# A change to a kernel

A Trainium2 kernel in raw Bass. Each change is traced through the code before it is run; then its result is given, and at the end why.

## The inputs

The reference program's inputs, by name, type and shape:

~~~text
x: float32 [3125, 256]
src: int32 [50000]
dst: int32 [50000]
edge_weight: float32 [50000]
L0_gnn_weight: float32 [256, 256]
L0_ffn_gate_w: float32 [256, 16]
L0_ffn_gate_b: float32 [16]
L0_ffn_w1: float32 [16, 256, 512]
L0_ffn_b1: float32 [16, 512]
L0_ffn_w2: float32 [16, 512, 256]
L0_ffn_b2: float32 [16, 256]
L0_ffn_gamma: float32 [256]
L0_ffn_beta: float32 [256]
L1_gnn_weight: float32 [512, 256]
L1_gnn_bias: float32 [256]
L1_ffn_Wg: float32 [256, 8]
L1_ffn_bg: float32 [8]
L1_ffn_W1: float32 [8, 256, 512]
L1_ffn_b1: float32 [8, 512]
L1_ffn_W2: float32 [8, 512, 256]
L1_ffn_b2: float32 [8, 256]
L2_gnn_Wq: float32 [2, 256, 256]
L2_gnn_Wk: float32 [2, 256, 256]
L2_gnn_Wv: float32 [2, 256, 256]
L2_gnn_Wo: float32 [2, 256, 256]
L2_gnn_ln_g: float32 [2, 256]
L2_gnn_ln_b: float32 [2, 256]
L2_gnn_w1: float32 [256, 1024]
L2_gnn_b1: float32 [1024]
L2_gnn_w2: float32 [1024, 256]
L2_gnn_b2: float32 [256]
L2_ffn_gate_w: float32 [256, 8]
L2_ffn_gate_b: float32 [8]
L2_ffn_W1: float32 [8, 256, 512]
L2_ffn_b1: float32 [8, 512]
L2_ffn_W2: float32 [8, 512, 256]
L2_ffn_b2: float32 [8, 256]
L3_gnn_W_in: float32 [256, 256]
L3_gnn_b_in: float32 [256]
L3_gnn_W1: float32 [3, 256, 256]
L3_gnn_b1: float32 [3, 256]
L3_gnn_g1: float32 [3, 256]
L3_gnn_be1: float32 [3, 256]
L3_gnn_W2: float32 [3, 256, 256]
L3_gnn_b2: float32 [3, 256]
L3_gnn_g_out: float32 [3, 256]
L3_gnn_b_out: float32 [3, 256]
L3_ffn_router_w: float32 [32, 256]
L3_ffn_router_b: float32 [32]
L3_ffn_W1: float32 [32, 256, 64]
L3_ffn_b1: float32 [32, 64]
L3_ffn_W2: float32 [32, 64, 256]
L3_ffn_b2: float32 [32, 256]
~~~

## The kernel

This version passes the check below. Parts that the changes do not touch are left out, as marked.

~~~python
import concourse.bass as bass
from concourse import mybir
from contextlib import ExitStack, contextmanager
FP = mybir.dt.float32
BF = mybir.dt.bfloat16
I32 = mybir.dt.int32
U32 = mybir.dt.uint32
ALU = mybir.AluOpType
ACT = mybir.ActivationFunctionType
AX = mybir.AxisListType
P = 128
D = 256
KD = D // P
NODES = 3125
NT = (NODES + P - 1) // P
NPAD = NT * P
LAST = NODES - (NT - 1) * P
EDGES = 50000
COLS = -(-EDGES // (P * 8)) * 8
# ... lines 20 to 22 left out
EU = 16
# ... lines 24 to 26 left out
CHUNKS = -(-((P * COLS + NT * (P - 1)) // P) // EU) * EU
SPAN_S = 2 * P
NS = -(-NPAD // SPAN_S)
BINS = NS * NT
STRIP = NT * SPAN_S
PAIR = 2 * NT
PAIRS = -(-NS // 2)
PIECES = -(-((P * COLS + BINS * (P - 1)) // P) // 8) * 8
HEADS = 8
DH = D // HEADS
EPS = 1e-5
BIG = float(2.0 ** 99)
SPARE = 1 + 2 * NPAD
BLOCKS = P // HEADS
WAVES = CHUNKS // BLOCKS
SPAN = WAVES * P
# ... lines 43 to 48 stand in the diff
    for i in range(unroll):
        step(i, i, 0)
    if n // unroll > 1:
        with eng.Fori(1, n // unroll) as k:
# ... lines 53 to 61 left out
def wait_staged(pool, sem, count, passed):
# ... lines 63 to 66 left out
    def link(ins):
        n[0] += 1
        ins.then_inc(sem, 1)
        eng.wait_ge(sem, n[0])
    return link
class Stage:
    def __init__(self, nc, stack):
        self.nc, self.stack, self.sems = nc, stack, []
    def sem(self, name):
        self.sems.append(self.nc.alloc_semaphore(f"{name}_{self.nc.next_id()}"))
        return self.sems[-1]
    def sb(self, name, shape, dt=FP):
        return self.stack.enter_context(self.nc.sbuf_tensor(f"{name}_{self.nc.next_id()}", shape, dt))
# ... lines 80 to 82 left out
        st = Stage(nc, stack)
# ... lines 84 to 89 left out
        self.chunks = Chunks(st)
        self.idx = st.sb(name + "_idx", [P, CHUNKS], I32)
        self.pay = st.sb(name + "_pay", [P, CHUNKS * 3])
class Routing:
    def __init__(self, st, picks, experts, weighted):
        self.chunks = token_chunks(picks, experts)
        self.bin = st.sb("bin", [1, self.chunks], I32)
        self.idx = st.sb("idx", [P, self.chunks], I32)
        self.home = st.sb("home", [P, self.chunks], I32)
# ... lines 99 to 106 stand in the diff
        self.ident = st.sb("ident", [P, P])
        self.ident_bf = st.sb("ident_bf", [P, P], BF)
        self.ones = st.sb("ones", [P, P])
        self.before = st.sb("before", [P, P])
        self.banks = st.stack.enter_context(nc.psum_tensor("banks", [P, 8 * 512], FP))
        self.ps = [self.banks[:, i * 512:(i + 1) * 512] for i in range(8)]
        self.table = nc.dram_tensor("table", (NPAD, D), FP, kind="Internal").ap()
        self.pairs = nc.dram_tensor("pairs", (NPAD, 2 * D), FP, kind="Internal").ap()
        self.spill = nc.dram_tensor("spill", (CHUNKS // GS, P, GS * D), FP, kind="Internal").ap()
# ... lines 116 to 122 stand in the diff
        self.piece_end = st.sb("piece_end", [1, PAIR * PAIRS], I32)
def tile_of(buf, t, width=D):
    return buf[:, bass.ds(t * width, width)]
def tile_rows(table, t):
    return table[bass.ds(t * P, P), :]
def make_constants(nc, K):
    with stage(nc) as st:
        ii = st.sb("ii", [P, PIECES], I32)
        made, ready, chain = st.sem("made"), st.sem("ready"), st.sem("chain")
        with nc.Block() as block:
            @block.gpsimd
            def _(pool):
                nc.gpsimd.iota(ii[:, :], pattern=[[1, PIECES]], base=0, channel_multiplier=0).then_inc(made, 1)
                nc.gpsimd.memset(K.ident[:, :], 0.0).then_inc(chain, 1)
# ... lines 137 to 147 left out
def load_nodes(nc, K, x, beside):
    with stage(nc) as st:
        zeroed, loaded = st.sem("zeroed"), st.sem("loaded")
# ... lines 151 to 175 left out
    G, rc, base = (st.sb(x, [parts, bins]) for x in ("G", "rc", "base"))
# ... lines 177 to 179 left out
            st.sb("past", [bins, slots]))
# ... lines 181 to 184 left out
def bin_starts(nc, K, dve, link, total, cols, bufs, rows, counted):
    S, G, rc, ci, ni, nf, ce, start, base = bufs
    V = nc.vector
# ... lines 188 to 201 left out
def chunk_bins(nc, K, dve, link, ce, ends, past, compared, chunk_bin):
# ... lines 203 to 214 left out
def place(nc, K, total, picks, parts, bins, cols, slots, chunk_bin):
    with stage(nc) as st:
        S = st.sb("S", [parts, bins * cols])
        T = st.sb("T", [parts, bins * cols]) if len(picks) > 1 else S
        st_bufs, base, ce, ends, past = start_buffers(st, S, parts, bins, slots)
        pos = st.sb("pos", [parts, cols])
        posi = st.sb("posi", [parts, cols], I32)
        lane = st.sb("lane", [parts, cols], I32)
        chunk = st.sb("chunk", [parts, cols], I32)
        S3 = S[:, :].rearrange("p (b c) -> p b c", c=cols)
        T3 = T[:, :].rearrange("p (b c) -> p b c", c=cols)
        chain, rows, counted = st.sem("chain"), st.sem("rows_counted"), st.sem("all_counted")
        compared = [st.sem("compared"), st.sem("binned")]
        with nc.Block() as block:
            @block.tensor
            def _(pe):
                pe.wait_ge(rows, 1)
                count_products(nc, K, st_bufs, parts, bins).then_inc(counted, 1)
                count_bins(nc, K, pe, past, compared)
            @block.vector
            def _(dve):
                link = linker(dve, chain)
                V = nc.vector
                bin_starts(nc, K, dve, link, total, cols, st_bufs, rows, counted)
                link(V.tensor_scalar(base[:, :], base[:, :], -1.0, None, ALU.add))
                for mask, lanes, chunks in picks:
                    m3 = mask.rearrange("p (b c) -> p b c", c=cols)
                    for b in range(bins):
                        last = V.scalar_tensor_tensor(T3[:, b, :], S3[:, b, :], base[:, b:b + 1], m3[:, b, :],
                                                      ALU.add, ALU.mult)
                    link(last)
                    link(V.tensor_reduce(pos[:, :], T3.rearrange("p b c -> p c b"), AX.X, ALU.add))
                    link(V.tensor_copy(posi[:, :], pos[:, :]))
                    V.tensor_scalar(lane[:, :], posi[:, :], P - 1, None, ALU.bitwise_and)
                    link(V.tensor_scalar(chunk[:, :], posi[:, :], 7, None, ALU.logical_shift_right))
                    V.tensor_copy(lanes, lane[:, :])
                    link(V.tensor_copy(chunks, chunk[:, :]))
                chunk_bins(nc, K, dve, link, ce, ends, past, compared, chunk_bin)
class Scatter:
    def __init__(self, nc, st, table, row, pay):
        self.nc, self.table, self.row, self.pay, self.words = nc, table, row, pay, table.shape[1]
        self.landed = [st.sem(f"landed{h}") for h in range(4)]
        self.next, self.sent = 0, [0] * 4
    def columns(self, pool, count, ready=None):
        W = self.words
# ... lines 260 to 275 left out
    n, chunks = lane.shape[1], home.shape[1]
# ... lines 277 to 280 left out
        at = st.sb("at", [P, n, chunks])
        row, second, own, spare = (st.sb(x, [P, chunks]) for x in ("row", "second", "own", "spare"))
        own_i = st.sb("own_i", [P, chunks], I32)
        chain, numbered = st.sem("chain"), st.sem("numbered")
        made, placed, done = (st.sem(x) for x in ("made", "placed", "done"))
# ... lines 286 to 320 left out
class Digits:
    def __init__(self, nc, K, st, L):
        self.L, self.J = L, P // L
        self.same, self.prior, self.less = (st.sb(x, [P, P]) for x in ("same", "prior", "less"))
        self.late = st.sb("late", [P, 4, P], BF)
        self.one = st.sb("one", [P, L])
    def fill(self, nc, K, link):
        V, L, J = nc.vector, self.L, self.J
        three = lambda x: x[:, :].rearrange("p (j l) -> p j l", l=L)
# ... lines 330 to 335 left out
class PieceStarts:
    def __init__(self, st, N):
        self.ci, self.ni = (st.sb(x, [P, N], I32) for x in ("ci", "ni"))
        self.nf, self.upto, self.sums, self.ends = (st.sb(x, [P, N]) for x in ("nf", "upto", "sums", "ends"))
        self.summed, self.lowered = st.sem("summed"), st.sem("lowered")
    def tensor(self, nc, K, pe, digits):
        L, N = digits.L, self.nf.shape[1]
# ... lines 343 to 347 left out
        V = nc.vector
# ... lines 349 to 361 left out
        self.all, self.pair = st.sb("all", [P, N]), st.sb("pair", [P, NT])
        self.sums = st.sb("sums", [P, N])
# ... lines 364 to 373 left out
        V = nc.vector
# ... lines 375 to 390 left out
def rank(nc, K, digits, low, high, N, starts, row, slots, beside):
# ... lines 392 to 398 left out
    digit_iota, nought = K.ps[7][:, 0:WIDEST], K.ps[7][:, WIDEST:WIDEST + 1]
    fills = -(-NB // BF5)
    with stage(nc) as st:
# ... lines 402 to 404 left out
        counts = places[:, :, :, :].rearrange("p b d n -> p (b d n)")[:, 0:N * NB]
# ... lines 406 to 448 left out
            S = st2.sb("S", [P, N * NB])
# ... lines 450 to 503 left out
        with stage(nc) as st3:
# ... lines 505 to 510 left out
                st3.sem(x) for x in ("turned", "copied", "paired", "masked", "muted", "looked", "picked", "reduced", "chain",
                                     "ready"))
# ... lines 513 to 515 left out
            with nc.Block() as block:
# ... lines 517 to 520 left out
                def _(pe):
                    for i in range(UNITS + 2):
# ... lines 523 to 543 left out
                        if 0 <= i - 2 < UNITS:
# ... lines 545 to 548 left out
                            for u in range(UNIT):
                                b, h = divmod(u, J)
                                bank = K.ps[6 + h][:, b * 2 * N:(b + 1) * 2 * N]
# ... lines 552 to 607 left out
def number_pieces(nc, K, ends, beside):
    half = PIECES // 2
    with stage(nc) as st:
        past = st.sb("past", [PAIR, PAIRS, PIECES], BF)
# ... lines 612 to 614 left out
        compared, summed, chain, ended, moved = (st.sem(x) for x in ("compared", "summed", "chain", "ended", "moved"))
        with nc.Block() as block:
# ... lines 617 to 635 left out
            def _(dve):
                link = linker(dve, chain)
                V = nc.vector
                V.tensor_scalar(end_i[:, :], ends[0:PAIR, :], 1.0, None, ALU.add).then_inc(ended, 1)
# ... lines 640 to 647 left out
                link(last)
                link(V.tensor_copy(K.piece_bin[:, :], bins[:, :]))
def number_chunks(nc, K, ends, beside):
# ... lines 651 to 657 stand in the diff
        with nc.Block() as block:
            @block.gpsimd
            def _(pool):
                beside(pool)
            @block.sync
            def _(sp):
                sp.wait_ge(numbered, 1)
                sp.dma_start(K.chunk_table, to.all[:, :]).then_inc(kept, 16)
                sp.wait_ge(kept, 16)
# ... lines 667 to 670 left out
            def _(dve):
                link = linker(dve, chain)
                link(nc.vector.memset(fresh[:, :], 1.0))
                chunk_bins(nc, K, dve, link, ends, flat, past, compared, to.bin)
# ... lines 675 to 682 stand in the diff
class Rows:
    def __init__(self, st, name):
        self.pay = st.sb(name + "_pay", [P, COLS * 3])
        self.row = st.sb(name + "_row", [P, COLS], I32)
LOW = 64
HIGH = NPAD // LOW
def load_keys(nc, K, src, dst, weight, of_bin, of_node, bins, nodes, digits):
    with stage(nc) as st:
# ... lines 691 to 695 left out
        tables = ((K.bin_table, (-1.0, -1.0, 0.0)), (K.dst_table, (0.0, -1.0, -1.0)))
# ... lines 697 to 746 left out
def read_table(nc, table, out, chunk_table=None, chunks=None):
# ... lines 748 to 756 left out
def place_edges(nc, K, src, dst, weight, bins, nodes, scatter):
# ... lines 758 to 762 left out
    with stage(nc) as st:
# ... lines 764 to 766 left out
        pieces, chunks = PieceStarts(st, PAIRS), NodeStarts(st, HIGH)
# ... lines 768 to 791 left out
def build_adjacency(nc, K):
    QUADS = PIECES // 4
    RQ = 3
# ... lines 795 to 798 left out
        zeros = st.sb("zeros", [P, 512])
        lanes = st.sb("lanes", [P, RQ, 4, P])
        spans = st.sb("spans", [P, RQ, 4, SPAN_S])
        strips = st.sb("strips", [P, HELD * SPAN_S])
        cleared, placed, summed, evacuated, copied = (
            st.sem(x) for x in ("cleared", "placed", "summed", "evacuated", "copied"))
        stored = [st.sem(f"stored{h}") for h in range(2)]
        banks = -(-(BINS + 1) // 2)
# ... lines 807 to 875 left out
class Ring:
    R, SLICE = 5, 5
    def __init__(self, nc, K, st):
        self.K, self.slices, self.groups = K, NT // self.SLICE, -(-NS // 2)
# ... lines 880 to 894 left out
def spmm(nc, K, x, out, ring, beside=None):
    R, SLICE, GROUPS, slices = ring.R, ring.SLICE, ring.groups, ring.slices
    with stage(nc) as st:
        used, kept = st.sem("used"), st.sem("kept")
# ... lines 899 to 945 left out
def layer_norm(nc, K, src, dst, affine=None, residual=False, beside=None, ahead=None, landed=None):
# ... lines 947 to 954 left out
        passed = [st.sem(f"passed{m}") for m in range(2)]
# ... lines 956 to 1008 left out
def dense(nc, K, sources, weights, bias, outs, norm=None, ahead=None):
    width = sum(o[0] for o in outs)
    nsrc = len(sources)
    tables = [o for o in outs if o[1] in ("table", "both")]
# ... lines 1013 to 1021 left out
        staged, turned, copied, summed, written = (st.sem(n) for n in ("staged", "turned", "copied", "summed", "written"))
# ... lines 1023 to 1030 left out
        stat, chain, var_ok, root, scaled, normed, kept = (
            st.sem(x) for x in ("stat", "chain", "var_ok", "root", "scaled", "normed", "kept"))
# ... lines 1033 to 1052 left out
                        tab, src = (target, ring[:, j, n, 0:wd]) if kind == "table" else (target[1], tile_of(target[0], t, wd))
# ... lines 1054 to 1154 left out
                            to = ring[:, j, n, 0:wd] if kind == "table" else tile_of(target if kind == "sb" else target[0], t, wd)
# ... lines 1156 to 1171 left out
        loaded, tilted, copied, summed, written = (st.sem(x) for x in ("loaded", "tilted", "copied", "summed", "written"))
# ... lines 1173 to 1234 left out
        self.experts, self.hid, _ = w2.shape
# ... lines 1236 to 1246 left out
    experts, _, hid = w1.shape
# ... lines 1248 to 1251 left out
    R = 4
    LAG = 5
# ... lines 1254 to 1257 left out
        rows = st.sb("rows", [P, R, D])
# ... lines 1259 to 1262 left out
        gathered = [st.sem(f"gathered{j}") for j in range(R)]
        stored = [st.sem(f"stored{j}") for j in range(R)]
        spread, cleared = st.sem("spread"), st.sem("cleared")
        biased, turned, copied, hidden, acted, summed, written = (
            st.sem(x) for x in ("biased", "turned", "copied", "hidden", "acted", "summed", "written"))
# ... lines 1268 to 1370 left out
def combine(nc, K, picks, weights, first, dst, relu=False):
    G = 5
    with stage(nc) as st:
        rows = st.sb("rows", [P, 2 * picks, G, D])
# ... lines 1375 to 1406 left out
def route(nc, K, r, gate, experts, picks, mode, ahead):
    gate_w, gate_b = gate
    with stage(nc) as big:
# ... lines 1410 to 1412 left out
        lane, chunk = big.sb("lane", [P, picks * NT]), big.sb("chunk", [P, picks * NT])
# ... lines 1414 to 1417 left out
        with stage(nc) as st:
            top = st.sb("top", [P, NT * 8])
            at = st.sb("at", [P, NT * 8], U32)
# ... lines 1421 to 1423 left out
            chain, asked, answered, numbered = (st.sem(x) for x in ("chain", "asked", "answered", "numbered"))
# ... lines 1425 to 1477 left out
        part = [slice(p * NT, (p + 1) * NT) for p in range(picks)]
# ... lines 1479 to 1481 left out
def moe(nc, K, gate, w1, b1, w2, b2, picks, mode, func, relu_out=False, after=None):
    experts = w1.shape[0]
    with stage(nc) as st:
# ... lines 1485 to 1490 left out
        else:
            combine(nc, K, picks, r.weights, K.xn, K.agg)
            layer_norm(nc, K, K.agg, K.agg, affine=after, residual=True)
def one_hot(nc, edges, K, hot, i):
# ... lines 1495 to 1512 stand in the diff
        vals = st.sb("vals", [P, VALS, GS * D])
        hot = st.sb("hot", [P, HOTS, GS, P])
        hotT = st.sb("hotT", [P, 2, GS * P])
        prod = st.sb("prod", [P, 2, GS * D])
        msg = [buf[:, 0:GS * W].rearrange("p (q d) -> p q d", d=DH + 1) for buf in K.spare]
        scores = st.sb("scores", [P, 2, P])
# ... lines 1519 to 1525 stand in the diff
        after = st.sb("after", [HEADS, B + 1])
        past = st.sb("past", [HEADS, 2, B])
# ... lines 1528 to 1550 stand in the diff
                gather_rows(nc, pool, edges, K.pairs, rows, idxr, gathered, staged, passed, product, spilled, GS)
            @block.sync
            def _(sp):
                n = RING // GS
                for i in range(S + BEHIND):
                    if i < S:
                        j = i % n
                        sp.wait_ge(gathered[j], 16 * GS * (i // n + 1))
                        sp.dma_start(K.spill[i, :, :].rearrange("p (c d) -> p c d", d=D),
                                     rows[:, GS * j:GS * (j + 1), D:2 * D]).then_inc(spilled[j], 16)
                    g = i - BEHIND
                    if g >= 0:
                        sp.wait_ge(spilled[g % n], 16 * (g // n + 1))
                        if g >= VALS:
                            sp.wait_ge(weighed, g - VALS + 1)
                        sp.dma_start(vals[:, g % VALS, :], K.spill[g, :, :]).then_inc(loaded[g % VALS], 16)
            @block.vector
# ... lines 1568 to 1580 stand in the diff
                                    ALU.mult).then_inc(weighed, 1)
                def peaks_of_rows(v):
                    dve.wait_ge(flipped, v + 1)
                    V.tensor_tensor_scan(peak[:, 0:P], G.reset[:, v, 0:P], flat, -BIG, ALU.add, ALU.max)
                    link(V.tensor_tensor_scan(peak[:, P:2 * P][:, ::-1], G.reset[:, v, 1:P + 1][:, ::-1], flat[:, ::-1],
                                              -BIG, ALU.add, ALU.max))
                    V.tensor_tensor(ends[:, :, :], G.of_block[:, :].unsqueeze(1).broadcast_to([P, 2, B]),
                                    peak[:, P - 1:P + 1].unsqueeze(2).broadcast_to([P, 2, B]), ALU.mult).then_inc(ended, 1)
                def carry(v):
                    a = v * B
                    dve.wait_ge(moved, v + 1)
                    V.tensor_tensor_scan(before[:, a + 1:a + B + 1], G.through_f[:, a:a + B], small[:, 0:B],
                                         before[:, a:a + 1], ALU.add, ALU.max)
                    link(V.tensor_tensor_scan(after[:, 0:B][:, ::-1], G.through_r[:, a:a + B][:, ::-1],
                                              small[:, B:2 * B][:, ::-1], -BIG, ALU.add, ALU.max))
                    V.tensor_tensor(past[:, 0, :], before[:, a:a + B], G.joint[:, a:a + B], ALU.add)
                    if v:
                        V.tensor_scalar(risen[:, :], after[:, 0:1], before[:, a:a + 1], before[:, a:a + 1], ALU.max,
                                        ALU.subtract)
                    V.tensor_tensor(past[:, 1, :], after[:, 1:B + 1], G.joint[:, a + 1:a + B + 1], ALU.add).then_inc(carried, 1)
                def shift(v):
                    dve.wait_ge(spread, v + 1)
                    link(V.tensor_tensor(ends[:, :, :], spans.rearrange("p (w b) -> p w b", b=B),
                                         G.of_block[:, :].unsqueeze(1).broadcast_to([P, 2, B]), ALU.mult))
                    if v:
                        V.tensor_scalar(head_hot[:, :], K.iota[0:HEADS, 0:P], G.lane[:, v:v + 1], None, ALU.is_equal)
                    link(V.tensor_reduce(into[:, :], ends[:, :, :], AX.X, ALU.add))
                    link(V.tensor_tensor_scan(peak[:, 0:P], G.reset[:, v, 0:P], flat, into[:, 0:1], ALU.add, ALU.max))
                    if v:
                        dve.wait_ge(faded, v)
                        V.scalar_tensor_tensor(head_fade[:, :], K.ident[0:HEADS, 0:HEADS], fade[:, 0:1],
                                               K.ident[0:HEADS, 0:HEADS], ALU.mult, ALU.subtract).then_inc(framed, 1)
                    link(V.tensor_tensor_scan(peak[:, P:2 * P][:, ::-1], G.reset[:, v, 1:P + 1][:, ::-1],
                                              peak[:, 0:P][:, ::-1], into[:, 1:2], ALU.add, ALU.max))
                    V.tensor_tensor(over[:, :], flat, peak[:, P:2 * P], ALU.subtract).then_inc(shifted, 1)
# ... lines 1616 to 1796 stand in the diff
        turned = st.sem("turned")
        with nc.Block() as block:
            @block.tensor
            def _(pe):
                for g, group in enumerate(groups):
# ... lines 1802 to 1804 left out
                    last.then_inc(turned, 1)
            def copies(parity, wait, copy):
                for g, group in enumerate(groups):
                    if g % 2 == parity:
                        wait(turned, g + 1)
# ... lines 1810 to 1824 left out
        self.of_headT = st.sb("of_headT", [HEADS, P])
# ... lines 1826 to 1829 left out
def find_segments(nc, K, edges, G):
    B = BLOCKS
    C = CHUNKS
    with stage(nc) as st:
# ... lines 1834 to 1843 left out
        with nc.Block() as block:
# ... lines 1845 to 1859 left out
            def _(dve):
                link = linker(dve, chain)
                V = nc.vector
                ident = K.ident[:, :]
# ... lines 1864 to 1888 left out
        at = t * SPAN_S + t % 2 * P
# ... lines 1890 to 1899 left out
        fetched, raised, kept = st.sem("fetched"), st.sem("raised"), st.sem("kept")
        loaded, staged, biased, turned, copied, hidden, acted, summed, added = (
            st.sem(x) for x in ("loaded", "staged", "biased", "turned", "copied", "hidden", "acted", "summed", "added"))
# ... lines 1903 to 1990 left out
        self.weights = st.sb("weights", [P, 2, layers, KD, D])
        self.columns = st.sb("columns", [P, 2, 3, layers, KD])
        self.stats = st.sb("stats", [P, KD, FEATURE_GROUPS * 6])
        self.scale, self.shift = st.sb("scale", [P, KD]), st.sb("shift", [P, KD])
# ... lines 1995 to 2008 left out
        mv, rstd, tmp, scale = (st.sb(x, shape) for x, shape in (("mv", [P, KD, 2]), ("rstd", [P, KD]), ("tmp", [P, KD]),
                                                                 ("scale", [P, KD])))
        ready, summed, written, measured, chain, asked, root = (
            st.sem(x) for x in ("ready", "summed", "written", "measured", "chain", "asked", "root"))
# ... lines 2013 to 2078 left out
        normed, turned, written = (st.sem(x) for x in ("normed", "turned", "written"))
# ... lines 2080 to 2123 left out
        spmm(nc, K, K.xn, K.agg, ring, beside=beside[0])
# ... lines 2125 to 2128 left out
        layer_norm(nc, K, K.x, K.xn, ahead=ring.ahead)
        spmm(nc, K, K.xn, K.agg, ring, beside=beside[1])
# ... lines 2131 to 2133 left out
    acc = K.room
# ... lines 2135 to 2138 left out
        G = Segments(st)
# ... lines 2140 to 2180 left out
        st.stack.enter_context(nc.allow_non_contiguous_dma(reason="short rows of biases and of the L3 router"))
        K = Core(nc, st)
# ... lines 2183 to 2226 left out
~~~

## The check

Each version is built for the chip and then run in the instruction-level simulator with its race detector on. The run must end, and the outputs must be finite and agree with the reference within bounds. A version can fail by a data race, a semaphore race, a deadlock, NaN or inf, wrong values, a read of memory that it has not written, or a refusal by the build. The simulator fills memory that was never written with NaN and refuses most reads of bytes that still belong to an earlier tile. The race detector takes semaphore waits and drains, with what follows from them, as order. Queue order serves between TensorE's matmuls and transposes, except in the row-tile case below; on another engine it does not order a compute instruction's write after an earlier compute instruction's read, whatever the distance. It also counts as data races, when nothing orders them, two engines on one PSUM bank and 32-partition quadrant, reads included; two matmuls from different row tiles of one tiling mode into one bank and quadrant; and two Pool instructions in which different Q7 cores both read or both write the same 16 partitions, the cores being counted from each operand's start partition. A wait on an engine's compute instruction covers its earlier compute instructions. Most reads of SBUF or PSUM bytes last written under another tensor's name are refused, padding included.

## Change 1, to the kernel above

~~~diff
--- before.py
+++ after.py
@@ -43,6 +43,7 @@
 RUNS = 4
 GS = 4
 WIDE = HEADS * (DH + 1)
+SUMS = 3
 def token_chunks(picks, experts):
     return (picks * NPAD + experts * (P - 1)) // P
 def steps(eng, n, unroll, lag, step):
@@ -99,8 +100,8 @@
         self.weights = [st.sb(f"weight{p}", [P, NT]) for p in range(picks)] if weighted else None
 class Chunks:
     def __init__(self, st):
-        self.all = st.sb("chunks", [1, 2 * CHUNKS + 1], I32)
-        self.bin, self.bank = self.all[:, 0:CHUNKS], self.all[:, CHUNKS:2 * CHUNKS + 1]
+        self.all = st.sb("chunks", [1, 4 * CHUNKS], I32)
+        self.bin, self.bank, self.next, self.ended = (self.all[:, n * CHUNKS:(n + 1) * CHUNKS] for n in range(4))
 class Core:
     def __init__(self, nc, st):
         self.iota = st.sb("iota", [P, PIECES])
@@ -116,7 +117,7 @@
         self.home_rows = nc.dram_tensor("home_rows", (SPARE + token_chunks(2, 16) * P, D), FP, kind="Internal").ap()
         self.bin_table = nc.dram_tensor("bin_table", (PIECES * P, 3), FP, kind="Internal").ap()
         self.adjacency = nc.dram_tensor("adjacency", (NS, P, STRIP), FP, kind="Internal").ap()
-        self.chunk_table = nc.dram_tensor("chunk_table", (1, 2 * CHUNKS + 1), I32, kind="Internal").ap()
+        self.chunk_table = nc.dram_tensor("chunk_table", (1, 4 * CHUNKS), I32, kind="Internal").ap()
         self.parked = nc.dram_tensor("parked", (P, NT * D), FP, kind="Internal").ap()
         self.dst_table = nc.dram_tensor("dst_table", (CHUNKS * P, 3), FP, kind="Internal").ap()
         self.piece_bin = st.sb("piece_bin", [1, PIECES], I32)
@@ -651,7 +652,8 @@
     with stage(nc) as st:
         flat, past = st.sb("flat", [NT, NT + 1]), st.sb("past", [NT, CHUNKS])
         fresh, nth = st.sb("fresh", [1, CHUNKS + 1]), st.sb("nth", [1, CHUNKS + 1])
-        nth_i = st.sb("nth_i", [1, CHUNKS + 1], I32)
+        third_i = st.sb("third_i", [1, CHUNKS + 1], I32)
+        third, turn_of, other = (st.sb(x, [1, CHUNKS + 1]) for x in ("third", "turn_of", "other"))
         to = Chunks(st)
         chain, numbered, kept = st.sem("chain"), st.sem("numbered"), st.sem("kept")
         compared = [st.sem("compared"), st.sem("binned")]
@@ -675,8 +677,18 @@
                 link(nc.vector.tensor_copy(nth[:, 0:CHUNKS], K.ps[2][0:1, 0:CHUNKS]))
                 link(nc.vector.tensor_tensor(fresh[:, 1:CHUNKS], nth[:, 1:CHUNKS], nth[:, 0:CHUNKS - 1], ALU.not_equal))
                 link(nc.vector.tensor_tensor_scan(nth[:, :], fresh[:, :], fresh[:, :], 0.0, ALU.add, ALU.max))
-                link(nc.vector.tensor_copy(nth_i[:, :], nth[:, :]))
-                nc.vector.tensor_scalar(to.bank, nth_i[:, :], 1, None, ALU.bitwise_and).then_inc(numbered, 1)
+                link(nc.vector.tensor_scalar(third_i[:, :], nth[:, :], 171.0, None, ALU.mult))
+                link(nc.vector.tensor_scalar(third_i[:, :], third_i[:, :], 9, None, ALU.logical_shift_right))
+                link(nc.vector.tensor_copy(third[:, :], third_i[:, :]))
+                link(nc.vector.scalar_tensor_tensor(turn_of[:, :], third[:, :], -float(SUMS), nth[:, :], ALU.mult, ALU.add))
+                nc.vector.tensor_scalar(to.bank, turn_of[:, 0:CHUNKS], float(8 - SUMS), 512.0, ALU.add, ALU.mult)
+                link(nc.vector.tensor_scalar(third[:, :], turn_of[:, :], float(SUMS - 1), -float(SUMS), ALU.is_ge, ALU.mult))
+                link(nc.vector.tensor_tensor(other[:, :], turn_of[:, :], third[:, :], ALU.add))
+                nc.vector.tensor_scalar(to.next, other[:, 0:CHUNKS], float(9 - SUMS), 512.0, ALU.add, ALU.mult)
+                link(nc.vector.tensor_scalar(third[:, :], turn_of[:, :], 0.0, float(SUMS), ALU.is_equal, ALU.mult))
+                link(nc.vector.tensor_tensor(other[:, :], turn_of[:, :], third[:, :], ALU.add))
+                last = nc.vector.tensor_scalar(to.ended, other[:, 1:CHUNKS + 1], float(7 - SUMS), 512.0, ALU.add, ALU.mult)
+                last.then_inc(numbered, 1)
 class Keys:
     def __init__(self, st, name):
         self.low, self.high = st.sb(name + "_low", [P, COLS]), st.sb(name + "_high", [P, COLS])
@@ -1495,18 +1507,18 @@
     at = edges.pay[:, bass.ds(i * (3 * GS), 3 * GS)].rearrange("p (c w) -> p c w", w=3)[:, :, 1]
     return nc.vector.tensor_tensor(hot, K.iota[:, 0:P].unsqueeze(1).broadcast_to([P, GS, P]),
                                    at.unsqueeze(2).broadcast_to([P, GS, P]), ALU.is_equal)
-LAG = 8
+LAG = 9
 RING = 16
-HOTS = 10
+HOTS = 11
 MSGS = 2
 VALS = 3
-BEHIND = 5
+BEHIND = 6
 def attention(nc, K, edges, G, q, acc):
     S = CHUNKS // GS
     GW = BLOCKS // GS
     B = BLOCKS
     W = WIDE
-    BIN, BANK = edges.chunks.bin, edges.chunks.bank
+    BIN, BANK, NEXT, ENDED = edges.chunks.bin, edges.chunks.bank, edges.chunks.next, edges.chunks.ended
     with stage(nc) as st:
         idxr = st.sb("idxr", [P, 2 * RING], I32)
         rows = st.sb("rows", [P, RING, 2 * D])
@@ -1519,7 +1531,7 @@
         weights = st.sb("weights", [P, 2, P])
         peak = st.sb("peak", [P, 2 * P])
         over = st.sb("over", [P, P])
-        zeros = st.sb("zeros", [P, W])
+        nought = st.sb("nought", [1, P + W], BF)
         ends = st.sb("ends", [P, 2, B])
         into = st.sb("into", [P, 2])
         before = st.sb("before", [HEADS, CHUNKS + 1])
@@ -1528,23 +1540,33 @@
         risen, fade = st.sb("risen", [HEADS, 1]), st.sb("fade", [HEADS, 1])
         head_hot, head_fade = st.sb("head_hot", [HEADS, P]), st.sb("head_fade", [HEADS, HEADS])
         lowered = st.sb("lowered", [P, HEADS])
-        turns = K.ps[0]
-        misc = K.ps[5]
+        turns, misc = K.ps[0], K.ps[4]
         flat, spans, scale = misc[:, 0:P], misc[:, P:P + 2 * B], misc[:, P + 2 * B:P + 2 * B + HEADS]
         small = misc[0:HEADS, P + 2 * B + HEADS:P + 4 * B + HEADS]
         gathered = [st.sem(f"gathered{j}") for j in range(RING // GS)]
         spilled = [st.sem(f"spilled{j}") for j in range(RING // GS)]
         loaded = [st.sem(f"loaded{j}") for j in range(VALS)]
-        staged, passed, onehot, turned, copied, queried, product, scored = (
-            st.sem(x) for x in ("staged", "passed", "onehot", "turned", "copied", "queried", "product", "scored"))
+        staged, passed, onehot, turned, copied, queried, halved, product, scored = (
+            st.sem(x) for x in ("staged", "passed", "onehot", "turned", "copied", "queried", "halved", "product", "scored"))
         flipped, chain, ended, moved, carried, spread, faded, framed, shifted, raised, returned, weighted = (
             st.sem(x) for x in ("flipped", "chain", "ended", "moved", "carried", "spread", "faded", "framed", "shifted",
                                 "raised", "returned", "weighted"))
-        scaled, read, rescaled, weighed, slotted, cleared, summed, kept, zeroed = (
-            st.sem(x) for x in ("scaled", "read", "rescaled", "weighed", "slotted", "cleared", "summed", "kept", "zeroed"))
+        scaled, read, rescaled, weighed, slotted, cleared, summed, kept = (
+            st.sem(x) for x in ("scaled", "read", "rescaled", "weighed", "slotted", "cleared", "summed", "kept"))
+        def queries(c, hh):
+            return K.ps[1 + (2 * c + hh) % 3]
         def full(i):
             v = (i - 1) // GW - 1
             return v if (i - 1) % GW == 0 and 0 <= v < WAVES else None
+        def tables(engine, what, g):
+            least, most, why = what
+            _, values = nc.values_load_multi_w_load_instructions(
+                least[0:1, GS * g:GS * (g + 1)], [engine], min_val=most[0], max_val=most[1],
+                skip_runtime_bounds_check_because=why)
+            return values
+        tiles = (BIN, (0, NT - 1), "chunk_bins counts the tiles that end before a chunk, of all but the last")
+        sums, clears, full_sums = ((table, ((8 - SUMS) * 512, 7 * 512), "number_chunks writes the start of one of the banks of sums")
+                                   for table in (BANK, NEXT, ENDED))
         with nc.Block() as block:
             @block.gpsimd
             def _(pool):
@@ -1568,13 +1590,34 @@
             def _(dve):
                 V = nc.vector
                 link = linker(dve, chain)
+                def place(i):
+                    if i >= HOTS:
+                        dve.wait_ge(summed, GS * (i - HOTS + 1))
+                    one_hot(nc, edges, K, hot[:, i % HOTS, :, :], i).then_inc(onehot, 1)
+                def multiply(c):
+                    j = c % (RING // GS)
+                    dve.wait_ge(queried, c + 1)
+                    dve.wait_ge(gathered[j], 16 * GS * (c // (RING // GS) + 1))
+                    if c >= 2:
+                        dve.wait_ge(scored, c - 1)
+                    for hh in range(2):
+                        V.tensor_tensor(
+                            prod[:, c % 2, hh * 2 * D:(hh + 1) * 2 * D].rearrange("p (c d) -> p c d", d=D),
+                            queries(c, hh)[:, 0:2 * D].rearrange("p (c d) -> p c d", d=D),
+                            rows[:, GS * j + 2 * hh:GS * j + 2 * hh + 2, 0:D], ALU.mult).then_inc(product if hh else halved, 1)
+                def score(c):
+                    v, at = c // GW, c % GW * GS * HEADS
+                    dve.wait_ge(product, c + 1)
+                    if v >= 2 and at == 0:
+                        dve.wait_ge(flipped, v - 1)
+                    V.tensor_reduce(scores[:, v % 2, at:at + GS * HEADS],
+                                    prod[:, c % 2, :].rearrange("p (h d) -> p h d", d=DH), AX.X, ALU.add).then_inc(scored, 1)
                 def weigh(g):
-                    v = g // GW
+                    v, at = g // GW, g % GW * GS * HEADS
                     if g >= MSGS:
                         dve.wait_ge(summed, GS * (g - MSGS + 1))
                     dve.wait_ge(loaded[g % VALS], 16 * (g // VALS + 1))
                     dve.wait_ge(weighted, v + 1)
-                    at = g % GW * GS * HEADS
                     V.tensor_tensor(msg[g % MSGS][:, :, 0:DH],
                                     vals[:, g % VALS, :].rearrange("p (q d) -> p q d", d=DH),
                                     weights[:, v % 2, at:at + GS * HEADS].unsqueeze(2).broadcast_to([P, GS * HEADS, DH]),
@@ -1616,181 +1659,159 @@
                 def lower(v):
                     dve.wait_ge(scaled, v)
                     V.tensor_scalar(lowered[:, :], scale, 1.0, None, ALU.add).then_inc(read, 1)
-                def rescale(v):
-                    k = v * B
-                    b = dve.value_load(BANK[0:1, k:k + 1], min_val=0, max_val=1)
+                def rescale(v, start):
                     dve.wait_ge(read, v)
-                    dve.wait_ge(summed, k)
-                    dve.wait_ge(zeroed, k - 1)
-                    bank = K.banks[:, bass.ds(b * 512 + 6 * 512, W)].rearrange("p (h d) -> p h d", d=DH + 1)
+                    dve.wait_ge(summed, v * B)
+                    bank = K.banks[:, bass.ds(start, W)].rearrange("p (h d) -> p h d", d=DH + 1)
                     V.tensor_tensor(bank, bank, lowered[:, :].unsqueeze(2).broadcast_to([P, HEADS, DH + 1]),
                                     ALU.mult).then_inc(rescaled, 1)
-                V.memset(zeros[:, :], 0.0)
+                V.memset(nought[:, :], 0.0)
                 V.memset(before[:, 0:1], -BIG)
                 V.memset(after[:, B:B + 1], -BIG)
-                V.memset(K.banks[:, 6 * 512:8 * 512], 0.0)
+                V.memset(K.banks[:, (8 - SUMS) * 512:8 * 512], 0.0).then_inc(cleared, 1)
+                place(0)
                 V.memset(acc[:, :], 0.0).then_inc(cleared, 1)
-                dve.wait_ge(cleared, 1)
                 for i in range(S + LAG):
-                    last, done = full(i - 1), full(i - 2)
-                    if i < S:
-                        if i >= 2:
-                            dve.wait_ge(turned, i - 1)
-                        if i >= HOTS:
-                            dve.wait_ge(summed, GS * (i - HOTS + 1))
-                        one_hot(nc, edges, K, hot[:, i % HOTS, :, :], i).then_inc(onehot, 1)
-                    if i >= LAG:
-                        weigh(i - LAG)
-                    if done:
-                        lower(done)
-                    if last is not None:
-                        peaks_of_rows(last)
-                    c = i - 2
-                    if 0 <= c < S:
-                        j = c % (RING // GS)
-                        dve.wait_ge(queried, c + 1)
-                        dve.wait_ge(gathered[j], 16 * GS * (c // (RING // GS) + 1))
-                        if c >= 2:
-                            dve.wait_ge(scored, c - 1)
-                        for hh in range(2):
-                            mul = V.tensor_tensor(
-                                prod[:, c % 2, hh * 2 * D:(hh + 1) * 2 * D].rearrange("p (c d) -> p c d", d=D),
-                                K.ps[1 + 2 * (c % 2) + hh][:, 0:2 * D].rearrange("p (c d) -> p c d", d=D),
-                                rows[:, GS * j + 2 * hh:GS * j + 2 * hh + 2, 0:D], ALU.mult)
-                        mul.then_inc(product, 1)
-                    if last is not None:
-                        carry(last)
-                    if 0 <= c < S:
-                        dve.wait_ge(product, c + 1)
-                        v, at = c // GW, c % GW * GS * HEADS
-                        if v >= 2 and at == 0:
-                            dve.wait_ge(flipped, v - 1)
-                        V.tensor_reduce(scores[:, v % 2, at:at + GS * HEADS],
-                                        prod[:, c % 2, :].rearrange("p (h d) -> p h d", d=DH),
-                                        AX.X, ALU.add).then_inc(scored, 1)
-                    if last is not None:
-                        shift(last)
-                    if done:
-                        rescale(done)
+                    one, two, three, four = (full(i - n) for n in range(1, 5))
+                    if four:
+                        starts = tables(mybir.EngineType.DVE, sums, GW * four)
+                    if 0 <= i - 2 < S:
+                        multiply(i - 2)
+                    if two is not None:
+                        shift(two)
+                    if four:
+                        rescale(four, starts[0])
+                    if i + 1 < S:
+                        if i >= 1:
+                            dve.wait_ge(turned, i)
+                        place(i + 1)
+                    if one is not None:
+                        peaks_of_rows(one)
+                    if three:
+                        lower(three)
+                    if 0 <= i - 2 < S:
+                        score(i - 2)
+                    if 0 <= i + 1 - LAG < S:
+                        weigh(i + 1 - LAG)
+                    if one is not None:
+                        carry(one)
             @block.tensor
             def _(pe):
-                def values(g, banks, part):
+                def query(c, part, at):
+                    if part == 0:
+                        pe.wait_ge(copied, c + 1)
+                        if c >= 2:
+                            pe.wait_ge(product, c - 1)
+                    elif c >= 1:
+                        pe.wait_ge(halved, c)
+                    for n in (2 * part, 2 * part + 1):
+                        last = nc.tensor.matmul(queries(c, part)[:, n % 2 * D:(n % 2 + 1) * D],
+                                                hotT[:, c % 2, n * P:(n + 1) * P], tile_of(q, at[n]), start=True, stop=True)
+                    if part:
+                        last.then_inc(queried, 1)
+                def values(g, starts, others):
                     pe.wait_ge(weighed, g + 1)
                     pe.wait_ge(slotted, g + 1)
-                    for n in part:
+                    for n in range(GS):
                         k = GS * g + n
                         if k >= 2:
-                            pe.wait_ge(zeroed, k - 1)
+                            pe.wait_ge(kept, k - 1)
+                        nc.tensor.matmul(K.banks[:, bass.ds(others[n], W)], nought[0:1, 0:P], nought[0:1, P:P + W],
+                                         start=True, stop=True)
                         if k and k % B == 0:
                             pe.wait_ge(rescaled, k // B)
-                        nc.tensor.matmul(K.banks[:, bass.ds(banks[n] * 512 + 6 * 512, W)], hot[:, g % HOTS, n, :],
+                        nc.tensor.matmul(K.banks[:, bass.ds(starts[n], W)], hot[:, g % HOTS, n, :],
                                          K.spare[g % MSGS][:, n * W:(n + 1) * W],
                                          start=False, stop=True, skip_group_check=True).then_inc(summed, 1)
                 pe.wait_ge(cleared, 1)
                 for i in range(S + LAG):
-                    last, done = full(i - 1), full(i - 2)
+                    one, two, three = (full(i - n) for n in range(1, 4))
                     g = i - LAG
                     if 0 <= i - 1 < S:
-                        _, tiles = nc.values_load_multi_w_load_instructions(
-                            BIN[0:1, GS * (i - 1):GS * i], [mybir.EngineType.PE], min_val=0, max_val=NT - 1,
-                            skip_runtime_bounds_check_because="chunk_bins counts the tiles that end before a chunk, of all but the last")
+                        at = tables(mybir.EngineType.PE, tiles, i - 1)
                     if g >= 0:
-                        _, banks = nc.values_load_multi_w_load_instructions(
-                            BANK[0:1, GS * g:GS * (g + 1)], [mybir.EngineType.PE], min_val=0, max_val=1,
-                            skip_runtime_bounds_check_because="number_chunks writes one bit")
-                    if last is not None:
-                        pe.wait_ge(scored, GW * (last + 1))
-                        if last:
-                            pe.wait_ge(weighted, last)
-                        nc.tensor.transpose(flat, scores[:, last % 2, :], K.ident[:, :]).then_inc(flipped, 1)
+                        starts = tables(mybir.EngineType.PE, sums, g)
+                        others = tables(mybir.EngineType.PE, clears, g)
+                    if 0 <= i - 1 < S:
+                        query(i - 1, 0, at)
+                    if two is not None:
+                        pe.wait_ge(carried, two + 1)
+                        nc.tensor.matmul(spans, G.of_headT[:, :], past[:, :, :].rearrange("p w b -> p (w b)"), start=True,
+                                         stop=True).then_inc(spread, 1)
+                    if one is not None:
+                        pe.wait_ge(scored, GW * (one + 1))
+                        if one:
+                            pe.wait_ge(weighted, one)
+                        nc.tensor.transpose(flat, scores[:, one % 2, :], K.ident[:, :]).then_inc(flipped, 1)
+                    if 0 <= i - 1 < S:
+                        query(i - 1, 1, at)
                     if i < S:
                         pe.wait_ge(onehot, i + 1)
                         if i:
                             pe.wait_ge(copied, i)
                         for n in range(GS):
-                            turn_ = nc.tensor.transpose(turns[:, n * P:(n + 1) * P], hot[:, i % HOTS, n, :], K.ident[:, :])
-                        turn_.then_inc(turned, 1)
-                    if 0 <= i - 1 < S:
-                        c = i - 1
-                        pe.wait_ge(copied, c + 1)
-                        if c >= 2:
-                            pe.wait_ge(product, c - 1)
-                        for n, t in enumerate(tiles):
-                            query = nc.tensor.matmul(K.ps[1 + 2 * (c % 2) + n // 2][:, n % 2 * D:(n % 2 + 1) * D],
-                                                     hotT[:, c % 2, n * P:(n + 1) * P], tile_of(q, t), start=True, stop=True)
-                        query.then_inc(queried, 1)
-                    if done:
-                        pe.wait_ge(framed, done)
-                        pe.wait_ge(shifted, done + 1)
-                        nc.tensor.matmul(scale, head_hot[:, :], head_fade[:, :], start=True, stop=True).then_inc(scaled, 1)
-                    if last is not None:
-                        pe.wait_ge(ended, last + 1)
+                            last = nc.tensor.transpose(turns[:, n * P:(n + 1) * P], hot[:, i % HOTS, n, :], K.ident[:, :])
+                        last.then_inc(turned, 1)
+                    if g >= 0:
+                        if g == 0:
+                            pe.wait_ge(cleared, 2)
+                        values(g, starts, others)
+                    if one is not None:
+                        pe.wait_ge(ended, one + 1)
                         nc.tensor.matmul(small, G.of_head[:, :], ends[:, :, :].rearrange("p w b -> p (w b)"), start=True,
                                          stop=True).then_inc(moved, 1)
-                    if g >= 0:
-                        values(g, banks, range(0, 2))
-                    if done is not None:
-                        pe.wait_ge(raised, done + 1)
-                        if done:
-                            pe.wait_ge(read, done)
+                    if two is not None:
+                        pe.wait_ge(shifted, two + 1)
+                        if two:
+                            pe.wait_ge(framed, two)
+                            nc.tensor.matmul(scale, head_hot[:, :], head_fade[:, :], start=True, stop=True).then_inc(scaled, 1)
+                    if three is not None:
+                        pe.wait_ge(raised, three + 1)
+                        if three:
+                            pe.wait_ge(read, three)
                         nc.tensor.transpose(flat, over[:, :], K.ident[:, :]).then_inc(returned, 1)
-                    if g >= 0:
-                        values(g, banks, range(2, GS))
-                    if last is not None:
-                        pe.wait_ge(carried, last + 1)
-                        nc.tensor.matmul(spans, G.of_headT[:, :], past[:, :, :].rearrange("p w b -> p (w b)"), start=True,
-                                         stop=True).then_inc(spread, 1)
             @block.scalar
             def _(act):
-                def keep(k, t, b):
-                    act.wait_ge(summed, k + 1)
-                    if k:
-                        act.wait_ge(zeroed, k)
-                    bank = K.banks[:, bass.ds((1 - b) * 512 + 6 * 512, W)]
-                    nc.scalar.activation(tile_of(acc, t, W), bank, ACT.Copy).then_inc(kept, 1)
-                    act.wait_ge(kept, k + 1)
-                    nc.scalar.activation(bank, zeros[:, :], ACT.Copy).then_inc(zeroed, 1)
-                act.wait_ge(cleared, 1)
+                def slot(g):
+                    v, at = g // GW, g % GW * GS * HEADS
+                    if g >= MSGS:
+                        act.wait_ge(summed, GS * (g - MSGS + 1))
+                    act.wait_ge(weighted, v + 1)
+                    nc.scalar.activation(msg[g % MSGS][:, :, DH], weights[:, v % 2, at:at + GS * HEADS],
+                                         ACT.Copy).then_inc(slotted, 1)
+                act.wait_ge(cleared, 2)
                 for i in range(S + LAG):
-                    last, done = full(i - 1), full(i - 2)
+                    two, three = full(i - 2), full(i - 3)
                     g = i - LAG
                     if g >= 0:
-                        _, tiles = nc.values_load_multi_w_load_instructions(
-                            BIN[0:1, GS * g:GS * (g + 1)], [mybir.EngineType.Activation], min_val=0, max_val=NT - 1,
-                            skip_runtime_bounds_check_because="chunk_bins counts the tiles that end before a chunk, of all but the last")
-                        _, nexts = nc.values_load_multi_w_load_instructions(
-                            BANK[0:1, GS * g + 1:GS * (g + 1) + 1], [mybir.EngineType.Activation], min_val=0, max_val=1,
-                            skip_runtime_bounds_check_because="number_chunks writes one bit")
-                        v, at = g // GW, g % GW * GS * HEADS
-                        if g >= MSGS:
-                            act.wait_ge(summed, GS * (g - MSGS + 1))
-                        act.wait_ge(weighted, v + 1)
-                        nc.scalar.activation(msg[g % MSGS][:, :, DH], weights[:, v % 2, at:at + GS * HEADS],
-                                             ACT.Copy).then_inc(slotted, 1)
+                        at = tables(mybir.EngineType.Activation, tiles, g)
+                        starts = tables(mybir.EngineType.Activation, full_sums, g)
+                    if two:
+                        act.wait_ge(carried, two + 1)
+                        nc.scalar.activation(fade[:, :], risen[:, :], ACT.Exp, scale=-1.0).then_inc(faded, 1)
                     if i < S:
                         act.wait_ge(turned, i + 1)
                         if i >= 2:
                             act.wait_ge(queried, i - 1)
                         nc.scalar.activation(hotT[:, i % 2, :], turns, ACT.Copy).then_inc(copied, 1)
-                    if done is not None:
-                        act.wait_ge(shifted, done + 1)
+                    if two is not None:
+                        act.wait_ge(shifted, two + 1)
                         nc.scalar.activation(over[:, :], over[:, :], ACT.Exp).then_inc(raised, 1)
                     if g >= 0:
-                        for n in range(0, 2):
-                            keep(GS * g + n, tiles[n], nexts[n])
-                    if done is not None:
-                        act.wait_ge(returned, done + 1)
-                        if done >= 2:
-                            act.wait_ge(weighed, GW * (done - 1))
-                            act.wait_ge(slotted, GW * (done - 1))
-                        nc.scalar.activation(weights[:, done % 2, :], flat, ACT.Copy).then_inc(weighted, 1)
-                    if g >= 0:
-                        for n in range(2, GS):
-                            keep(GS * g + n, tiles[n], nexts[n])
-                    if last:
-                        act.wait_ge(carried, last + 1)
-                        nc.scalar.activation(fade[:, :], risen[:, :], ACT.Exp, scale=-1.0).then_inc(faded, 1)
-                act.wait_ge(zeroed, CHUNKS)
+                        for n in range(GS):
+                            k = GS * g + n
+                            act.wait_ge(summed, k + 1)
+                            nc.scalar.activation(tile_of(acc, at[n], W), K.banks[:, bass.ds(starts[n], W)],
+                                                 ACT.Copy).then_inc(kept, 1)
+                    if three is not None:
+                        act.wait_ge(returned, three + 1)
+                        if three >= 2:
+                            act.wait_ge(weighed, GW * (three - 1))
+                            act.wait_ge(slotted, GW * (three - 1))
+                        nc.scalar.activation(weights[:, three % 2, :], flat, ACT.Copy).then_inc(weighted, 1)
+                    if 0 <= g + 1 < S:
+                        slot(g + 1)
+                act.wait_ge(kept, CHUNKS)
 def turn(nc, K, src, dst):
     groups = [range(g, min(g + 4, WAVES)) for g in range(0, WAVES, 4)]
     with stage(nc) as st:
~~~

### Trace

1. The hunks in order.
   - `SUMS = 3` is new.
   - `Chunks.all` and `K.chunk_table` go from 2*CHUNKS+1 to 4*CHUNKS: bin, bank, next, ended.
   - `number_chunks` writes bank, next and ended as float offsets converted to I32, with new scratch `third_i`, `third`, `turn_of`, `other`.
   - `LAG` becomes 9, `HOTS` 11, `BEHIND` 6.
   - `attention`: `nought` replaces `zeros`, `misc` moves to bank 4, queries rotate over banks 1–3 with the new semaphore `halved`, sums use banks 5–7, and `zeroed` is gone.
   - All three compute engines' loops are reordered.

2. Constants. COLS = 392. CHUNKS = 53351 // 128 = 416, already a multiple of 16. S = 104, B = 16, GW = 4, WAVES = 26, W = 264.

3. Tables. `fresh[0]` and `fresh[CHUNKS]` stay 1.0, so `nth` starts at 1 and reaches at most 26. 171*3 = 513 >> 9 = 1 and 171*26 = 4446 >> 9 = 8, so `third` is nth // 3 and `turn_of` is nth % 3.
   - BANK is (turn+5)*512. NEXT is the following bank: turn 2 gives other -1, hence 5.
   - ENDED takes `other[:, 1:CHUNKS + 1]`, the bank before that of chunk k+1. Turn 0 gives 3+4 = 7, turn 1 gives 5.
   - The limits 2560..3584 hold, and 3584+264 stays inside 4096.

4. Does rewriting `third` or `other` overtake an unlinked reader? `to.next` reads `other` without a link, but the linked `third` write after it waits on its own completion, which covers `to.next`. `numbered` sits on the last op, so the store sees all four parts. The load back into `edges.chunks` is left out.

5. Query banks. (c,hh) uses bank 1+(2c+hh)%3: c=0 has 1,2; c=1 has 3,1; c=2 has 2,3. Part 0 of c follows (c-2,1), covered by `pe.wait_ge(product, c - 1)`. Part 1 follows (c-1,0), covered by `pe.wait_ge(halved, c)`. For c=1, part 1 waits for halved 1 before reusing bank 1. DVE's `multiply(i - 2)` heads its trip and needs only PE's previous trip, so there is no circle.

6. Wave schedule. `full` puts wave v's `one` at i = 4v+6, `two` at 4v+7, `three` at 4v+8, `four` at 4v+9. At i=6, PE waits scored 4, which DVE gives at i=5. At i=7, spans waits carried 1 from i=6. At i=8, PE's last instruction gives `returned`, ACT gives `weighted`, then `slot(0)` and `weigh(0)` proceed. PE's needs at i=8 before that (halved 7, onehot 9, raised 1) precede `weigh` on DVE. No deadlock there.

7. Bank 4 is shared by flat, spans, scale and small. Do PE writes overlap a reader? flat waits `weighted`; small waits `ended`; spans waits `carried`; scale waits `shifted`; the returning transpose waits `raised` and `read`. Each semaphore follows the last read of the preceding part, so each PE write is fenced.

8. Zeroing in `values`. At chunk k in bin b the K=1 matmul overwrites bank b+1 with `start=True`. `pe.wait_ge(kept, k - 1)` has completed the copy of k-2, and bin b-2, the bank's previous tenant, ended no later than k-2. ACT's pending copy of k-1 reads the bank before b, a third bank. Copy k runs beside PE's k+1: if k+1 opens a bin, ACT reads b while PE touches b+1 and b+2; otherwise ACT reads b-1 while PE touches b+1 and b.

9. Written bits. The zeroing matmul sets the bits over 264 columns, so later `start=False` matmuls add. The first bin's bank 6 is not zeroed by PE before that bin uses it, but DVE's memset of banks 5–7 leaves zeros there: adding or overwriting agree, as the Trainium skill's PSUM page says for a zero seed. `nought` is bf16 on one partition for both operands, written before `cleared` 1. Both that matmul and the 128-row one start at row 0, and the skill's TensorE page states that matmuls complete in program order.

10. `rescale`, wave 1: i=13, k=16, group 4. DVE waits summed 16, then scales bank b. PE may already zero b+1 and ACT reads b-1. An older copy k-3 could name b, but summed 16 implies PE passed kept 14, so copy 13 is done. PE's matmul waits `rescaled`. A bank for a new bin was zeroed at k-1, so scaling leaves zero.

11. ACT's copies into `acc`. The removed `act.wait_ge(kept, k + 1)` also separated copy k from copy k+1, and both write the same `acc` tile while the bin lasts. What orders them now? Copy k+1 waits summed k+2, and inside a group PE's k+1 waits only kept k, which is copy k-1. Inside a group only ACT's queue separates neighbours. The skill's TensorE page calls ACT strict FIFO, so the last copy, the complete sum, is issued last. The stated check denies queue order for a write after a read; this is a write after a write, with no read between. It stays the open risk.

12. Rings. `place(i+1)` waits summed 4(i-9), freeing group i-10, which PE handled at trip i-1. `weigh(i-8)` and `slot(i-8)` wait for the same group in the two-deep `msg`. SP loads g = i-6, waiting for weigh(i-9), which needs gathers only through i-3. Before store g+4 on the same `spilled` semaphore, the gather's reuse of the slot is handled by left-out `gather_rows`; BEHIND was already above 4.

13. Last trips. i = 112 runs values(103) and copies 412..415. DVE weighs 103 at i=111 and ACT slots 103 at i=111. The wave-25 rescale is at i=109. `act.wait_ge(kept, CHUNKS)` drains 416.

14. Space. `chunks` adds 3324 bytes, `hot` 2048, and `nought` saves 272. The total cannot be formed from the printed lines. PE holds twelve loaded values at once instead of eight; the limit is not printed.

15. Weighing. Banks, semaphores, rings and offsets close by named lines. The riskiest new access is the adjacent same-tile copy into `acc` inside a group (step 11), ordered by ACT's FIFO alone; if queue order does not serve there, a data race would come first. The riskiest new PSUM access, zeroing bank b+1, is closed by `pe.wait_ge(kept, k - 1)`. The version is expected to pass, with real doubt over the `acc` writes.

Verdict before the run: it passes the check (chance of passing: 60 in 100).

### Result

The version failed with a data race.

~~~text
RaceCondition: Single-core race (core 0)
WRITE(x_7572) without proper synchronization with prior op WRITE(x_7572) which is Activation instruction #1423, but this WRITE is only synchronized with Activation instructions through #1421.
Prior Instruction I-37281 : ACT Activation out=[dt.float32@x_7572_set:R[Activation_tmp_37279][[6600, 128], [1, 264]]] in=[dt.float32@banks_set:R[Activation_tmp_37273][[4096, 128], [1, 264]], 0, 1, 0] func=ActivationFunctionType.Copy  update:S[kept_21984]++1
Current Instruction I-37293 : ACT Activation out=[dt.float32@x_7572_set:R[Activation_tmp_37291][[6600, 128], [1, 264]]] in=[dt.float32@banks_set:R[Activation_tmp_37285][[4096, 128], [1, 264]], 0, 1, 0] func=ActivationFunctionType.Copy  update:S[kept_21984]++1
~~~

## Trying a fix

Step 11 of the trace found this fault: `x_7572` is `acc`, and I-37281 and I-37293 are two of ACT's copies from `K.banks`, both incrementing `kept`. The later write is ordered only through #1421, not through the prior #1423. A wait for `kept` at `k` has to precede copy `k`.

~~~diff
--- before.py
+++ after.py
@@ -1802,4 +1802,6 @@
                             k = GS * g + n
                             act.wait_ge(summed, k + 1)
+                            if k:
+                                act.wait_ge(kept, k)
                             nc.scalar.activation(tile_of(acc, at[n], W), K.banks[:, bass.ds(starts[n], W)],
                                                  ACT.Copy).then_inc(kept, 1)
~~~

Copies 0 to `k - 1` raise `kept` to `k` before copy `k` starts, across trips too, so every pair of writes to `acc` is ordered. ACT waits only on its own earlier instructions, hence no circle arises, and no count or space changes. The three banks of sums, the query banks and the parts of bank 4 close on a recount. What remains is a fault in left-out lines or in a later part of the kernel. Chance of passing: 86 in 100.

The patched version passed the check.

The run confirms that `act.wait_ge(kept, k)` removes the race and that no second fault showed in this check; the patched version was not run on a chip. The wait cures the fault. It gives up the overlap of neighbouring copies, also where chunk k opens a new bin and the two tiles differ. The tables, the three banks of sums and the reordered loops stay. No other printed place needs the same mend.

## Why change 1 failed

The rule comes from the check's statement: it takes semaphore waits and drains as order and grants queue order between TensorE's matmuls and transposes, except in the row-tile case. It grants none for a write after a write on ScalarE, and the run refused it for two such copies.

Before the change, `act.wait_ge(kept, k + 1)` in `keep` stood before the zeroing activation and ordered each copy before the next. It went with that activation.

On a chip the result is unclear. The Trainium skill's PSUM page calls ScalarE's queue strict FIFO, but its ScalarE page says back-to-back ACTIVATEs overlap by about 93 ns. Issue in FIFO order is not a wait for completion, and whether two such writes to one address land in order was not tested on a chip.

The trace in hindsight. Step 11 found the place, with the right semaphore arithmetic, but did not close it. It read the check's sentence as denying queue order only for "a write after a read; this is a write after a write". That clause does not grant queue order to other pairs; the statement grants it by name to TensorE only. The strict FIFO it cited concerns the chip's queue, and FIFO issue is not completion.

Step 11 itself named the removed wait as having separated the copies, which was the sign to look for what replaces it.

Step 15 then ranked a pair that no wait orders as doubt instead of as the finding. Such pairs are certain to occur: 416 chunks fall in only 25 tiles, so successive chunks share a bin. The patched version passed with one wait added, which agrees with the recount of the offsets and the bank rotation in steps 3, 5 and 8.

To carry over. When an edit removes an instruction together with its wait on the same engine, check whether that wait also ordered other accesses to the same bytes, such as successive writes to one tile; this run shows that on ScalarE the check did not take queue order between two such writes.
